# Rescheduling the last experts of the MoE FFN: expert 7's remainder slots are computed during expert 6

A Trainium2 kernel in raw Bass, reviewed for correctness before it was run.

## The reference

~~~python
import numpy as np
import jax
import jax.numpy as jnp
def _softmax(x, axis=-1):
    return jax.nn.softmax(x, axis=axis)
def _gelu(x):
    return jax.nn.gelu(x, approximate=True)
def _silu(x):
    return jax.nn.silu(x)
def _sigmoid(x):
    return jax.nn.sigmoid(x)
def _layernorm(x, axis=-1, eps=1e-05):
    m = jnp.mean(x, axis=axis, keepdims=True)
    v = jnp.var(x, axis=axis, keepdims=True)
    return (x - m) / jnp.sqrt(v + eps)
def _scatter_add(tgt, idx, src, axis=0):
    return tgt.at[idx].add(src)
def _segment_sum(src, seg, n):
    return jax.ops.segment_sum(src, seg, n)
kernel_name = 'mk_xattn_ffn_d1_seqx_r8_f7d8eb'
def setup_inputs(seed: int=0):
    np.random.seed(seed)
    _w = jnp.asarray
    def _rec_inputs():
        import jax
        import jax.numpy as jnp
        _rk = jax.random.key(seed)
        x = 4.136e-05 + 0.9999 * jax.random.normal(jax.random.fold_in(_rk, 1), (32, 56, 128), jnp.float32)
        _lenS = 56 - jax.random.randint(jax.random.fold_in(_rk, 7), (32,), 0, max(1, 56 // 4) + 1, jnp.int32)
        _lenS2 = 1500 - jax.random.randint(jax.random.fold_in(_rk, 8), (32,), 0, max(1, 1500 // 4) + 1, jnp.int32)
        _ctx_1024P = jax.random.normal(jax.random.fold_in(_rk, 11), (32, 16, 128), jnp.float32)
        _ctx_1024c = jax.random.dirichlet(jax.random.fold_in(_rk, 511), 0.3 * jnp.ones((16,), jnp.float32), (32, 1500))
        _ctx_1024t = jnp.einsum('bsk,bkd->bsd', _ctx_1024c, _ctx_1024P)
        _ctx_1024t = _ctx_1024t * jax.lax.rsqrt(jnp.mean(jnp.square(_ctx_1024t)) + 1e-12) * 0.953939
        ctx_1024 = 7.22013e-05 + 1.00017 * (_ctx_1024t + 0.3 * jax.random.normal(jax.random.fold_in(_rk, 611), (32, 1500, 128), jnp.float32))
        _validS = jnp.arange(56)[None, :] < _lenS[:, None]
        _validS2 = jnp.arange(1500)[None, :] < _lenS2[:, None]
        _causal = jnp.tril(jnp.ones((56, 56), dtype=bool))
        mask_BxSxS2_bf1 = jnp.ones((32, 56, 1500), dtype=bool)
        return (x, ctx_1024, mask_BxSxS2_bf1)
    x, ctx_1024, mask_BxSxS2_bf1 = _rec_inputs()
    def _L0_xattn_setup():
        import jax, jax.numpy as jnp
        import numpy as np
        B, T, C, H = (4, 256, 128, 16)
        HD = C // H
        key = jax.random.key(seed)
        ks = jax.random.split(key, 8)
        s = 0.02
        return {'k': jax.random.normal(ks[0], (B, T, C), jnp.float32), 'q': jax.random.normal(ks[1], (B, T, C), jnp.float32), 'v': jax.random.normal(ks[2], (B, T, C), jnp.float32), 'mask': jnp.ones((B, T, T), dtype=bool), 'Wk': jax.random.normal(ks[3], (C, C), jnp.float32) * s, 'bk': jnp.zeros((C,), jnp.float32), 'Wq': jax.random.normal(ks[4], (C, C), jnp.float32) * s, 'bq': jnp.zeros((C,), jnp.float32), 'Wv': jax.random.normal(ks[5], (C, C), jnp.float32) * s, 'bv': jnp.zeros((C,), jnp.float32), 'Wo': jax.random.normal(ks[6], (C, C), jnp.float32) * s, 'bo': jnp.zeros((C,), jnp.float32)}
    _L0_xattn_all = _L0_xattn_setup()
    _L0_xattn_in = {k: v for k, v in _L0_xattn_all.items() if k in ('Wk', 'bk', 'Wq', 'bq', 'Wv', 'bv', 'Wo', 'bo')}
    del _L0_xattn_all
    def _L0_ffn_setup():
        import jax, jax.numpy as jnp
        import numpy as np
        D_MODEL = 128
        FF = 512
        E = 8
        TOP_K = 2
        CAP_FACTOR = 1.25
        B, T = (4, 256)
        def _moe_forward(x, gate_w, gate_b, w1, b1, w2, b2):
            Bb, Tt, d = x.shape
            S = Bb * Tt
            C = int(CAP_FACTOR * S / E)
            xf = x.reshape(S, d)
            logits = xf @ gate_w + gate_b
            probs = jax.nn.softmax(logits, axis=1)
            topk_p, topk_i = jax.lax.top_k(probs, TOP_K)
            topk_pn = topk_p / jnp.sum(topk_p, axis=1, keepdims=True)
            rows = jnp.arange(S)
            w_te = jnp.zeros((S, E), xf.dtype).at[rows[:, None], topk_i].set(topk_pn)
            mask = jnp.zeros((S, E), bool).at[rows[:, None], topk_i].set(True)
            rank = jnp.cumsum(mask.astype(jnp.int32), axis=0)
            slot = jnp.where(mask & (rank <= C), rank - 1, C)
            e_grid = jnp.broadcast_to(jnp.arange(E), (S, E))
            t_grid = jnp.broadcast_to(rows[:, None], (S, E))
            buf = jnp.full((E, C + 1), S, jnp.int32).at[e_grid, slot].set(t_grid)
            idx = buf[:, :C]
            valid = idx < S
            x_pad = jnp.concatenate([xf, jnp.zeros((1, d), xf.dtype)], axis=0)
            xin = x_pad[idx]
            h = jax.nn.relu(jnp.einsum('ecd,edh->ech', xin, w1) + b1[:, None, :])
            out = jnp.einsum('ech,ehd->ecd', h, w2) + b2[:, None, :]
            w_pad = jnp.concatenate([w_te, jnp.zeros((1, E), xf.dtype)], axis=0)
            tok_w = w_pad[idx, jnp.arange(E)[:, None]]
            out = out * jnp.where(valid, tok_w, 0.0)[:, :, None]
            final = jnp.zeros((S + 1, d), xf.dtype).at[idx.reshape(-1)].add(out.reshape(-1, d))[:S]
            return final.reshape(Bb, Tt, d)
        key = jax.random.key(seed)
        ks = jax.random.split(key, 7)
        s = 0.02
        return {'x': jax.random.normal(ks[0], (B, T, D_MODEL), jnp.float32), 'gate_w': jax.random.normal(ks[1], (D_MODEL, E), jnp.float32) * s, 'gate_b': jnp.zeros((E,), jnp.float32), 'w1': jax.random.normal(ks[2], (E, D_MODEL, FF), jnp.float32) * s, 'b1': jnp.zeros((E, FF), jnp.float32), 'w2': jax.random.normal(ks[3], (E, FF, D_MODEL), jnp.float32) * s, 'b2': jnp.zeros((E, D_MODEL), jnp.float32)}
    _L0_ffn_all = _L0_ffn_setup()
    _L0_ffn_in = {k: v for k, v in _L0_ffn_all.items() if k in ('gate_w', 'gate_b', 'w1', 'b1', 'w2', 'b2')}
    del _L0_ffn_all
    return {'x': x, 'ctx_1024': ctx_1024, 'mask_BxSxS2_bf1': mask_BxSxS2_bf1, 'L0_xattn_Wk': _L0_xattn_in['Wk'], 'L0_xattn_bk': _L0_xattn_in['bk'], 'L0_xattn_Wq': _L0_xattn_in['Wq'], 'L0_xattn_bq': _L0_xattn_in['bq'], 'L0_xattn_Wv': _L0_xattn_in['Wv'], 'L0_xattn_bv': _L0_xattn_in['bv'], 'L0_xattn_Wo': _L0_xattn_in['Wo'], 'L0_xattn_bo': _L0_xattn_in['bo'], 'L0_ffn_gate_w': _L0_ffn_in['gate_w'], 'L0_ffn_gate_b': _L0_ffn_in['gate_b'], 'L0_ffn_w1': _L0_ffn_in['w1'], 'L0_ffn_b1': _L0_ffn_in['b1'], 'L0_ffn_w2': _L0_ffn_in['w2'], 'L0_ffn_b2': _L0_ffn_in['b2']}
def reference(x, ctx_1024, mask_BxSxS2_bf1, L0_xattn_Wk, L0_xattn_bk, L0_xattn_Wq, L0_xattn_bq, L0_xattn_Wv, L0_xattn_bv, L0_xattn_Wo, L0_xattn_bo, L0_ffn_gate_w, L0_ffn_gate_b, L0_ffn_w1, L0_ffn_b1, L0_ffn_w2, L0_ffn_b2):
    import jax
    import jax.numpy as jnp
    def _L0_xattn_ref(k, q, v, mask, Wk, bk, Wq, bq, Wv, bv, Wo, bo):
        import jax, jax.numpy as jnp
        import numpy as np
        B, T, C, H = (4, 256, 128, 16)
        HD = C // H
        Bn, Tk, Cn = k.shape
        Tq = q.shape[1]
        hd = Cn // H
        kp = (k @ Wk + bk).reshape(Bn, Tk, H, hd).transpose(0, 2, 1, 3)
        qp = (q @ Wq + bq).reshape(Bn, Tq, H, hd).transpose(0, 2, 1, 3)
        vp = (v @ Wv + bv).reshape(Bn, Tk, H, hd).transpose(0, 2, 1, 3)
        att = jnp.einsum('bhqd,bhkd->bhqk', qp, kp) * (1.0 / jnp.sqrt(jnp.float32(hd)))
        causal = jnp.tril(jnp.ones((Tq, Tk), dtype=bool))
        m = causal[None, None, :, :] & mask[:, None, :, :]
        att = jnp.where(m, att, jnp.float32(-1000000000.0))
        att = jax.nn.softmax(att, axis=-1)
        y = jnp.einsum('bhqk,bhkd->bhqd', att, vp)
        y = y.transpose(0, 2, 1, 3).reshape(Bn, Tq, Cn)
        return y @ Wo + bo
    def _L0_ffn_ref(x, gate_w, gate_b, w1, b1, w2, b2):
        import jax, jax.numpy as jnp
        import numpy as np
        D_MODEL = 128
        FF = 512
        E = 8
        TOP_K = 2
        CAP_FACTOR = 1.25
        B, T = (4, 256)
        def _moe_forward(x, gate_w, gate_b, w1, b1, w2, b2):
            Bb, Tt, d = x.shape
            S = Bb * Tt
            C = int(CAP_FACTOR * S / E)
            xf = x.reshape(S, d)
            logits = xf @ gate_w + gate_b
            probs = jax.nn.softmax(logits, axis=1)
            topk_p, topk_i = jax.lax.top_k(probs, TOP_K)
            topk_pn = topk_p / jnp.sum(topk_p, axis=1, keepdims=True)
            rows = jnp.arange(S)
            w_te = jnp.zeros((S, E), xf.dtype).at[rows[:, None], topk_i].set(topk_pn)
            mask = jnp.zeros((S, E), bool).at[rows[:, None], topk_i].set(True)
            rank = jnp.cumsum(mask.astype(jnp.int32), axis=0)
            slot = jnp.where(mask & (rank <= C), rank - 1, C)
            e_grid = jnp.broadcast_to(jnp.arange(E), (S, E))
            t_grid = jnp.broadcast_to(rows[:, None], (S, E))
            buf = jnp.full((E, C + 1), S, jnp.int32).at[e_grid, slot].set(t_grid)
            idx = buf[:, :C]
            valid = idx < S
            x_pad = jnp.concatenate([xf, jnp.zeros((1, d), xf.dtype)], axis=0)
            xin = x_pad[idx]
            h = jax.nn.relu(jnp.einsum('ecd,edh->ech', xin, w1) + b1[:, None, :])
            out = jnp.einsum('ech,ehd->ecd', h, w2) + b2[:, None, :]
            w_pad = jnp.concatenate([w_te, jnp.zeros((1, E), xf.dtype)], axis=0)
            tok_w = w_pad[idx, jnp.arange(E)[:, None]]
            out = out * jnp.where(valid, tok_w, 0.0)[:, :, None]
            final = jnp.zeros((S + 1, d), xf.dtype).at[idx.reshape(-1)].add(out.reshape(-1, d))[:S]
            return final.reshape(Bb, Tt, d)
        return _moe_forward(x, gate_w, gate_b, w1, b1, w2, b2)
    x = x + _L0_xattn_ref(ctx_1024, _layernorm(x, axis=-1), ctx_1024, mask_BxSxS2_bf1, L0_xattn_Wk, L0_xattn_bk, L0_xattn_Wq, L0_xattn_bq, L0_xattn_Wv, L0_xattn_bv, L0_xattn_Wo, L0_xattn_bo)
    x = x + _L0_ffn_ref(_layernorm(x, axis=-1), L0_ffn_gate_w, L0_ffn_gate_b, L0_ffn_w1, L0_ffn_b1, L0_ffn_w2, L0_ffn_b2)
    return x
_drawn_inputs = setup_inputs
def setup_inputs(seed=0):
    import zlib
    import numpy as np
    out = dict(_drawn_inputs(seed))
    spreads = {'L0_xattn_bk': (0.0, 2.0),
     'L0_xattn_bq': (0.0, 2.0),
     'L0_xattn_bv': (0.0, 0.308),
     'L0_xattn_bo': (0.0, 0.1),
     'L0_ffn_gate_b': (0.0, 0.1),
     'L0_ffn_b1': (0.0, 0.495),
     'L0_ffn_b2': (0.0, 0.1)}
    factors = {'L0_xattn_Wk': 8.0, 'L0_xattn_Wq': 8.0}
    for name, (base, spread) in spreads.items():
        noise = np.random.default_rng([zlib.crc32(name.encode()), seed]).standard_normal(out[name].shape)
        drawn = base * np.exp(spread * noise) if base else spread * noise
        out[name] = jnp.asarray(drawn.astype(out[name].dtype))
    for name, factor in factors.items():
        out[name] = (out[name] * factor).astype(out[name].dtype)
    return out
~~~

## The kernel before

This version passed the check below.

Parts that the change does not touch are left out, as marked.

~~~python
from contextlib import ExitStack
import numpy as np
import concourse.bass as bass
from concourse import mybir
B, S, S2, D = 32, 56, 1500, 128
H, HD = 16, 8
E, FF, TOP_K = 8, 512, 2
CAP = int(1.25 * B * S / E)
FULL, REST, STACK = 2, 32, 4
SLOTS = 128 * FULL + REST
RESTS = E // STACK
HIDS = STACK + 1
PAD = 64
PAIRS = B // 2
GP = 2
GROUPS = PAIRS // GP
GT = GP * 2 * PAD
UNITS = 2 * PAIRS
KEYS = S + 1
HP = H // 2
SLAB, SLABS = 32, 4
SH = SLAB // HD
VW = 2 * (HD + 1)
FC = FF // 128
WEIGHT, TOKEN, LOWER, MEAN, RSTD = D, D + E, D + E + 1, D + E + 2, D + E + 3
REC = D + E + 4
SINGLE = PAIRS - 5
ROUTED = [(0, 1)] + [(n, 2) for n in range(1, SINGLE, 2)] + [(n, 1) for n in range(SINGLE, PAIRS)]
ROUTE_OF = {first + i: r for r, (first, size) in enumerate(ROUTED) for i in range(size)}
LAST_OF = {first + size - 1: r for r, (first, size) in enumerate(ROUTED)}
RANKS_IN = {5: 0} | {last + 4: r for last, r in LAST_OF.items() if 0 < last <= SINGLE}
ZR, ZC = 3, 512
N_DST = TOP_K * PAIRS * 128
FAR = 8192.0
GONE = -1.0e30
CHUNKS = [(0, 8), (8, 5), (13, 3)]
KQ = 4
KCH = 25
N_KCH = S2 // KQ // KCH
WARM_START, WARM_SCATTER, WARM_LANDING = 11, 4, 5
CB_BEFORE, CB_VALID, CB_CAUSAL, CB_BASE, CB_ONE = 128, 256, 384, 384 + S, 384 + S + GP * E
CB = CB_ONE + 128
WQK_LAST, WQK_HEAD, WQK_EXPERT, WQK_TOKEN = 2 * D + 3, 2 * D + 3 + E, 2 * D + 3 + E + SH, 2 * D + 3 + 2 * E + SH
WQK_ROW, WQK_OWN = WQK_TOKEN + PAIRS, WQK_TOKEN + PAIRS + RESTS
WQK = WQK_OWN + RESTS * STACK
OUT = D + E
WVO_GB, WVO_BO = 2 * D + E, 2 * D + E + GP * E
WVO = WVO_BO + D
WG_GATE, WG_CENTRE, WG_BO = D, D + E, 2 * D + E
WG = WG_BO + 1
SCALE = float(1.0 / np.sqrt(np.float32(HD)))
# ... lines 52 to 73 left out
PLACE = bank_order()
# ... lines 75 to 80 left out
def build(nc, x, x_t, ctx_t, ctx, mask, wqk, wvo, wg, consts_b, w1, b1, w2, b2, out):
    f32, bf16, i32, u8 = mybir.dt.float32, mybir.dt.bfloat16, mybir.dt.int32, mybir.dt.uint8
    ALU, ACT, X = mybir.AluOpType, mybir.ActivationFunctionType, mybir.AxisListType.X
    add, sub, mult = ALU.add, ALU.subtract, ALU.mult
    with ExitStack() as stack:
        def sb(name, shape, dt=f32):
            return stack.enter_context(nc.sbuf_tensor(name, shape, dt))
        def sem(name):
            return stack.enter_context(nc.semaphore(name))
        def dram(name, shape, dt=f32):
            return nc.dram_tensor(name, shape, dt, kind="Internal").ap()
# ... lines 92 to 160 left out
        xr = sb("xr", [128, RESTS, REC])
        xgT = sb("xgT", [128, E, SLOTS])
        hid = [sb(f"hid{i}", [128, FC, SLOTS]) for i in range(HIDS)]
        b2w = sb("b2w", [128, FULL, D])
        ow = [sb(f"ow{i}", [128, FULL, D]) for i in range(2)]
        dst_i = [sb(f"dst_i{i}", [128, FULL], i32) for i in range(2)]
        upper = sb("upper", [128, FULL])
        b2_rest = sb("b2_rest", [128, RESTS, D])
        rest_own, rest_upper = sb("rest_own", [128, RESTS, STACK]), sb("rest_upper", [128, RESTS])
        rest_w, rest_i = sb("rest_w", [128, RESTS]), sb("rest_i", [128, RESTS], i32)
        rest_b2w, rest_ow = sb("rest_b2w", [128, RESTS, D]), sb("rest_ow", [128, RESTS, D])
# ... lines 172 to 174 left out
        score_p = stack.enter_context(nc.psum_tensor("score_p", [128, SLABS, 512], f32))
        bank = [score_p[:, i, :] for i in range(SLABS)]
        bank += [stack.enter_context(nc.psum_tensor(f"bank{i}", [128, 512], f32)) for i in range(SLABS, 8)]
        named = dict(zip("EFGH", bank[0:SLABS])) | {b: t[:, :] for b, t in zip("ABCD", bank[4:8])}
        score_v = score_p[:, :, 0:SH * KEYS].rearrange("q i (h k) -> q i h k", k=KEYS)
        x_in = [sem(f"x_in{i}") for i in range(3)]
        ctx_in = [sem(f"ctx_in{i}") for i in range(3)]
        wqk_in, mask_in, wvo_in, wb_in, consts_in, wg_in, xT_in = (
            sem(n) for n in ("wqk_in", "mask_in", "wvo_in", "wb_in", "consts_in", "wg_in", "xT_in"))
        mean_done, slow_dma, slow_step = (
            sem(n) for n in ("mean_done", "slow_dma", "slow_step"))
        slots_cleared, choices_cleared, zeros_done, empties_done = (
            sem(n) for n in ("slots_cleared", "choices_cleared", "zeros_done", "empties_done"))
        passed = {n: sem(f"passed_{n}") for n in ("dve", "pool", "act")}
        const_step, warm_done, one_done, mask_d, mf_d, some_d, bias_done, bias_late, bias_gone, probs_clear, vals_clear = (
            sem(n) for n in ("const_step", "warm_done", "one_done", "mask_d", "mf_d", "some_d", "bias_done", "bias_late", "bias_gone",
                             "probs_clear", "vals_clear"))
        table_in = sem("table_in")
        ident_done, heads_clear, bk_head_done = sem("ident_done"), sem("heads_clear"), sem("bk_head_done")
        flag_step, flag_done, bqs_done = (sem(n) for n in ("flag_step", "flag_done", "bqs_done"))
        gate_clear, gate_w_d, gate_x_d = (sem(n) for n in ("gate_clear", "gate_w_d", "gate_x_d"))
        nb_d, late_step, late_d, den_d, first_d = (sem(n) for n in ("nb_d", "late_step", "late_d", "den_d", "first_d"))
        vals_first, minus_d = sem("vals_first"), sem("minus_d")
        xr_more, sent = sem("xr_more"), sem("sent")
        stat1_d, mv1_d, ve1_d, rs1_d, xn_v, xn_g, xbo_d, keys_first = (
            sem(n) for n in ("stat1_d", "mv1_d", "ve1_d", "rs1_d", "xn_v", "xn_g", "xbo_d", "keys_first"))
        filled = {b: sem(f"filled_{b}") for b in "ABCDEFGH"}
        emptied = {b: sem(f"emptied_{b}") for b in "ABCDEFGH"}
        score_d, max_d, sub_d, rden_d = (sem(n) for n in ("score_d", "max_d", "sub_d", "rden_d"))
        stat2_d, mv2_d, ve2_d, rs2_d = (sem(n) for n in ("stat2_d", "mv2_d", "ve2_d", "rs2_d"))
        logits_d, top_d, top_i_d, onehot_d, ratio_d, weigh_step, weigh_d, taken_d, earlier_d, place, slot_d, token_d, lower_d = (
            sem(n) for n in ("logits_d", "top_d", "top_i_d", "onehot_d", "ratio_d", "weigh_step", "weigh_d", "taken_d", "earlier_d",
                             "place", "slot_d", "token_d", "lower_d"))
        disp_out = sem("disp_out")
        w1_in, w2_in = sem("w1_in"), sem("w2_in")
        xg_in = [sem(f"xg_in{e}") for e in range(E)]
        xgn_d, xrn_d = sem("xgn_d"), sem("xrn_d")
        xgT_d, xgT_ev, up_d, hid_a, hid_v = (sem(n) for n in ("xgT_d", "xgT_ev", "up_d", "hid_a", "hid_v"))
        down_d, b2w_d, upper_d, dst_d, ow_d = (sem(n) for n in ("down_d", "b2w_d", "upper_d", "dst_d", "ow_d"))
        xr_in, xrT_d, xrT_ev, rest_step, rest_set, rest_down_d, rest_ow_d, b2_rest_in = (
            sem(n) for n in ("xr_in", "xrT_d", "xrT_ev", "rest_step", "rest_set", "rest_down_d", "rest_ow_d", "b2_rest_in"))
        comb_out = [sem(f"comb_out{i}") for i in range(2)]
        comb_rest = sem("comb_rest")
        lower_in = sem("lower_in")
        upper_in = [sem(f"upper_in{c}") for c in range(len(CHUNKS))]
# ... lines 220 to 254 left out
        def _(sp):
# ... lines 256 to 267 left out
            for k in range(TOP_K):
                sp.dma_start(choice_d[N_DST // TOP_K * k:N_DST // TOP_K * (k + 1)].rearrange("(p b n) d -> p b (n d)", p=128, n=ZC // D),
                             zeros[:].unsqueeze(1).broadcast_to([128, PAIRS * D // ZC, ZC])).then_inc(choices_cleared, 16)
            sp.dma_start(b1_s[:], b1).then_inc(wb_in, 16)
            sp.dma_start(b2_s[:], b2.partition_broadcast(128).rearrange("p (e d) -> p e d", e=E)).then_inc(wb_in, 16)
            for k, c, e in rest_places():
                sp.dma_start(b2_rest[REST * c:REST * (c + 1), k, :], b2[D * e:D * (e + 1)].partition_broadcast(REST))\
                    .then_inc(b2_rest_in, 16)
            sp.dma_start(w1_s[:], w1v).then_inc(w1_in, 16)
            sp.dma_start(w2_s[:], w2v).then_inc(w2_in, 16)
            sp.wait_ge(disp_out, 16 * TOP_K * PAIRS)
            for e in range(E):
# ... lines 280 to 283 left out
                if e == 0:
                    sp.dma_start(xr[:, 1], slots_d.rearrange("(k c s) r -> k c s r", c=STACK, s=SLOTS)[1, :, 128 * FULL:])\
                        .then_inc(xr_more, 16)
            sp.wait_ge(comb_out[0], 16 * FULL * 4)
            sp.wait_ge(comb_out[1], 16 * FULL * 3)
# ... lines 289 to 298 left out
        def _(pool):
# ... lines 300 to 311 left out
            def keep(tiles):
                n = tiles.stop - tiles.start
                gp.tensor_copy(mf[:, tiles, :], m8[:, tiles, :]).then_inc(mf_d, 1)
                pool.wait_ge(mf_d, 1 if tiles.start == 0 else 2)
                gp.tensor_tensor(mc[:, tiles, :], mf[:, tiles, :], causal.unsqueeze(1).broadcast_to([128, n, S]), mult)\
                    .then_inc(mask_d, 1)
# ... lines 318 to 321 left out
            def normalise(t):
# ... lines 323 to 329 left out
                for n in range(GP * t, GP * (t + 1)):
                    gp.tensor_scalar(xn[:, n, :], xs[:, n, :], rs1[:, n:n + 1], nb1[:, n:n + 1], mult, add).then_inc(xn_g, 1)
            def means():
                pool.wait_ge(flag_done, 1)
                flag = pool.value_load(all_gone[0:1, 0:1], min_val=0, max_val=1)
                with pool.If(flag > 0):
                    gp.memset(key_sum[:], 0.0).then_inc(slow_step, 1)
                    quarters = ctx.rearrange("b (w c k) d -> (b w) c k d", w=KQ, k=KCH)
                    with pool.Fori(0, N_KCH) as c:
# ... lines 339 to 342 left out
                        with pool.Fori(0, KCH) as k:
                            pool.wait_ge(slow_step, c * KCH + k + 1)
                            gp.tensor_tensor(key_sum[:], key_sum[:], keys_c[:, k, :], add).then_inc(slow_step, 1)
                    pool.wait_ge(slow_step, N_KCH * KCH + 1)
                    pool.dma_start(sums_d, key_sum[:]).then_inc(slow_dma, 16)
# ... lines 348 to 350 left out
                    for w in range(KQ):
                        gp.tensor_tensor(mean[:], mean[:], quarter[:, w, :], add).then_inc(slow_step, 1)
                        pool.wait_ge(slow_step, N_KCH * KCH + 2 + w)
                    gp.tensor_scalar(mean[:], mean[:], 1.0 / S2, None, mult).then_inc(slow_step, 1)
                    pool.wait_ge(slow_step, N_KCH * KCH + 2 + KQ)
                pool.sem_inc(mean_done, 1)
            def power2(n):
                pool.wait_ge(mv2_d, n + 1)
                gp.tensor_scalar(ve2[:, n:n + 1], x2[:, n, RSTD:RSTD + 1], 1e-5, None, add).then_inc(ve2_d, 1)
                pool.wait_ge(ve2_d, n + 1)
                gp.tensor_tensor(x2[:, n, RSTD:RSTD + 1], ve2[:, n:n + 1], minus_half[:, 0:1], ALU.pow).then_inc(rs2_d, 1)
            def weigh(r):
# ... lines 363 to 371 left out
                pool.wait_ge(weigh_step, 2 * r + 2)
                gp.tensor_tensor(x2[:, tiles, WEIGHT:WEIGHT + E], shares[:, 0, tiles], shares[:, 1, tiles], add).then_inc(weigh_d, 1)
            def count(r):
                first, size = ROUTED[r]
                pool.wait_ge(taken_d, r + 1)
                for n in range(first, first + size):
                    pool.wait_ge(earlier_d, n + 1)
                    gp.tensor_tensor(earlier[:, n + 1, :], earlier[:, n, :], taken[:, n, :], add).then_inc(earlier_d, 1)
            def scatter(n, k):
                r = ROUTE_OF[n]
# ... lines 382 to 391 left out
                gp.indirect_dma_start(
                    out=slots_d, out_offset=bass.IndirectOffsetOnAxis(ap=slot_i[:, k, n:n + 1], axis=0),
                    in_=x2[:, n, :], in_offset=None, bounds_check=E * SLOTS - 1, oob_is_err=False).then_inc(disp_out, 16)
            def add_bo(t):
                gp.tensor_tensor(x2[:, GP * t:GP * (t + 1), 0:D], xs[:, GP * t:GP * (t + 1), :],
                                 bo_s.unsqueeze(1).broadcast_to([128, GP, D]), add).then_inc(xbo_d, 1)
            power1(0)
            pool.wait_ge(mask_in, 16)
# ... lines 400 to 455 left out
            def send(e, i):
# ... lines 457 to 459 left out
                for t in range(FULL):
                    pool.wait_ge(ow_d, FULL * e + t + 1)
                    scatter_results(ow[i][:, t, :], dst_i[i][:, t:t + 1], comb_out[i])
            def send_rest(k, done):
# ... lines 464 to 473 left out
        def _(act):
# ... lines 475 to 480 left out
            act.wait_ge(one_done, 1)
            sc.activation(rows_kept[:], one_row[0:1, 0:1], ACT.Exp).then_inc(table_in, 1)
            def empty_queries(t):
                wait_filled(act, "q", t)
# ... lines 485 to 498 left out
            def empty_norm(t):
                wait_filled(act, "norm", t)
                sc.activation(xnT[t % 2][:], at("norm", t)[:, 0:GT], ACT.Copy).then_inc(emptied_by("norm", t), 1)
            def copy_values(t, bank_part):
                projected = bank_part.rearrange("k (p h two d) -> k p h two d", p=GP, two=2, d=HD)
# ... lines 504 to 528 left out
            def ratios(n):
                act.wait_ge(top_d, n + 1)
                sc.activation(ratio[:, n:n + 1], top[:, n, 0:1], ACT.Exp, bias=top[:, n, 1:2], scale=-1.0).then_inc(ratio_d, 1)
            def dens(r):
                first, size = ROUTED[r]
                act.wait_ge(ratio_d, first + size)
                sc.activation(den[:, first:first + size], ratio[:, first:first + size], ACT.Copy, bias=1.0).then_inc(den_d, 1)
            act.wait_ge(wqk_in, 16)
            act.wait_ge(bk_head_done, 1)
# ... lines 538 to 540 left out
            act.wait_ge(mask_d, 2)
            sc.activation(bias[:, GP:, 0:S], mc[:, GP:, :], ACT.Copy, bias=GONE, scale=-GONE).then_inc(bias_late, 1)
            empty_keys(1)
            empty_norm(1)
            act.wait_ge(gate_clear, 1)
            wait_filled(act, "gates", 0)
            sc.activation(gate_c[:, 0:E], at("gates", 0)[:, 0:E], ACT.Copy).then_inc(emptied_by("gates", 0), 1)
            exponential(0)
            wait_filled(act, "mean", 0)
            for i in range(3):
                act.wait_ge(ctx_in[i], 16)
            sc.activation(ctxT[:, :, S], at("mean", 0)[:, 0:B], ACT.Copy).then_inc(emptied_by("mean", 0), 1)
            empty_queries(1)
            act.wait_ge(vals_clear, 3)
# ... lines 555 to 559 left out
            sc.activation(wvo_s[:, 2 * D:2 * D + E], at("gate_w", 0)[:, 0:E], ACT.Copy)
            sc.activation(gate_bo[:], at("gate_w", 0)[:, E:E + 1], ACT.Copy).then_inc(emptied_by("gate_w", 0), 1)
            exponential(1)
            empty_keys(2)
            wait_filled(act, "gate_x", 0)
            wait_emptied(act, "gate_w", 0)
            sc.activation(gate_xT[:], at("gate_x", 0), ACT.Identity, bias=gate_bo[:]).then_inc(emptied_by("gate_x", 0), 1)
            empty_queries(2)
            exponential(2)
# ... lines 569 to 571 left out
            for n in range(4, PAIRS):
# ... lines 573 to 582 left out
                if n % 2 == 0:
                    empty_y(n - 2)
                    if g + 1 < GROUPS:
                        empty_keys(g + 1)
                else:
                    empty_y(n - 2)
                    if g + 1 < GROUPS:
# ... lines 590 to 597 left out
            for n in range(PAIRS - 3, PAIRS):
                ratios(n)
                dens(ROUTE_OF[n])
            act.wait_ge(wb_in, 32)
            act.wait_ge(disp_out, 16 * TOP_K * PAIRS)
            by_expert = slots_d.rearrange("(k c s) r -> k c s r", c=STACK, s=SLOTS)[:, :, 128 * FULL:]
            act.dma_start(xr[:, 0], by_expert[0]).then_inc(xr_in, 16)
            def empty_rest(k):
                act.wait_ge(xrT_d, k + 1)
                part = bank[6][:, 0:128] if k == 0 else bank[5][:, 2 * 128:3 * 128]
                sc.activation(xgT[:, STACK * k:STACK * (k + 1), 128 * FULL:SLOTS], part.rearrange("d (e r) -> d e r", r=REST), ACT.Copy)\
                    .then_inc(xrT_ev, 1)
            def expert(e, i):
                act.wait_ge(xgT_d, e + 1)
                if e == 1:
                    empty_rest(1)
                sc.activation(xgT[:, e, 0:128 * FULL], bank[4 + i][:, 0:128 * FULL], ACT.Copy).then_inc(xgT_ev, 1)
                if e == 0:
                    empty_rest(0)
                for f in (0, 2):
                    act.wait_ge(up_d, FC * e + f + 1)
                    sc.activation(hid[e % HIDS][:, f, :], bank[f][:, 0:SLOTS], ACT.Relu, bias=b1_s[:, e, f:f + 1])\
                        .then_inc(hid_a, 1)
            for e in range(E):
                expert(e, e % 2)
            for c in (0, 2):
                store(act, c)
        @block.vector
        def _(dve):
            ve = nc.vector
            def moments(t):
                dve.wait_ge(x_tile_in(t), 16)
                for n in range(GP * t, GP * (t + 1)):
                    ve.bn_stats(stat1[:, n, :], xs[:, n, :]).then_inc(stat1_d, 1)
            def spread(t):
                dve.wait_ge(stat1_d, GP * (t + 1))
                hold(dve, passed["dve"])
                for n in range(GP * t, GP * (t + 1)):
                    ve.bn_aggr(mv1[:, n, :], stat1[:, n, :]).then_inc(mv1_d, 1)
                dve.wait_ge(mv1_d, GP * (t + 1))
                pairs = slice(GP * t, GP * (t + 1))
                ve.tensor_scalar(ve1[:, pairs], mv1[:, pairs, 1], 1e-5, None, add).then_inc(ve1_d, 1)
                if t > 0:
                    ve.tensor_scalar(minus1[:, pairs], mv1[:, pairs, 0], -1.0, None, mult).then_inc(minus_d, 1)
# ... lines 642 to 680 left out
            def residual(n):
                dve.wait_ge(xbo_d, n // GP + 1)
                dve.wait_ge(gate_x_d, 1)
                wait_filled(dve, "out", n)
                ve.tensor_tensor(x2[:, n, 0:OUT], x2[:, n, 0:OUT], at("out", n)[:, 0:OUT], add).then_inc(emptied_by("out", n), 1)
                wait_emptied(dve, "out", n)
                ve.bn_stats(stat2[:, n, :], x2[:, n, 0:D]).then_inc(stat2_d, 1)
                dve.wait_ge(stat2_d, n + 1)
                ve.bn_aggr(x2[:, n, MEAN:RSTD + 1], stat2[:, n, :]).then_inc(mv2_d, 1)
            def choose(n):
# ... lines 691 to 693 left out
                dve.wait_ge(logits_d, n + 1)
                ve.max(top[:, n, :], logits[:, n, :]).then_inc(top_d, 1)
                dve.wait_ge(top_d, n + 1)
                ve.max_index(top_i[:, n, :], top[:, n, :], logits[:, n, :]).then_inc(top_i_d, 1)
                if n in LAST_OF:
# ... lines 699 to 705 left out
                    dve.wait_ge(onehot_d, r + 1)
                    ve.tensor_tensor(taken[:, tiles], onehot[:, 0, tiles], onehot[:, 1, tiles], add).then_inc(taken_d, 1)
                    ve.tensor_tensor(x2[:, tiles, LOWER], top_i[:, tiles, 0], top_i[:, tiles, 1], ALU.min).then_inc(lower_d, 1)
            def slots(r):
# ... lines 710 to 715 left out
                dve.wait_ge(place, 2 * r + 1)
                ve.scalar_tensor_tensor(slot_e[:, tiles], over[:, tiles], FAR, rank, mult, add).then_inc(emptied_by("rank", r), 1)
                wait_emptied(dve, "rank", r)
                ve.tensor_tensor(slot_k[:, :, tiles], onehot[:, :, tiles],
# ... lines 720 to 767 left out
            any_kept(slice(0, GP), 0)
            ve.tensor_scalar(bias[:, 0:GP, 0:S], mc[:, 0:GP, :], -1.0, -GONE, add, mult).then_inc(bias_done, 1)
            dve.wait_ge(some_d, 1)
            ve.tensor_scalar(bias[:, 0:GP, S], some[:, 0:GP], GONE, None, mult).then_inc(bias_done, 1)
            wait_filled(dve, "q", 0)
            dve.wait_ge(bqs_done, 1)
            hold(dve, passed["dve"])
            ve.tensor_scalar(queries[0][:], at("q", 0)[:, 0:GT], SCALE, bqs[:], mult, add).then_inc(emptied_by("q", 0), 1)
            spread(1)
            maxima(0)
            subtract(0)
            any_kept(slice(GP, PAIRS), 1)
            dve.wait_ge(some_d, 2)
            ve.tensor_scalar(bias[:, GP:, S], some[:, GP:], GONE, None, mult).then_inc(bias_gone, 1)
            flag()
            maxima(1)
# ... lines 784 to 841 left out
            def set_rest():
                dve.wait_ge(b2_rest_in, 16 * E)
                for k in range(RESTS):
                    first = WEIGHT + STACK * k
                    ve.tensor_tensor(rest_own[:, k, :], xr[:, k, first:first + STACK], own_expert[:, k, :], mult)\
                        .then_inc(rest_step, 1)
                ve.tensor_tensor(rest_upper[:], xr[:, :, LOWER], row_expert, ALU.is_lt).then_inc(rest_step, 1)
                dve.wait_ge(rest_step, RESTS + 1)
                ve.reduce_sum(rest_w[:], rest_own[:], X).then_inc(rest_step, 1)
                ve.scalar_tensor_tensor(rest_i[:], rest_upper[:], float(PAIRS * 128), xr[:, :, TOKEN], mult, add)\
                    .then_inc(rest_set, 1)
                dve.wait_ge(rest_step, RESTS + 2)
# ... lines 854 to 856 left out
                dve.wait_ge(xg_in[e], 16)
                hold(dve, passed["dve"])
                for t in range(FULL):
                    ve.tensor_scalar(xg[:, e, t, 0:D], xg[:, e, t, 0:D], xg[:, e, t, MEAN:MEAN + 1], xg[:, e, t, RSTD:RSTD + 1],
                                     sub, mult).then_inc(xgn_d, 1)
            def normalise_rest(k):
                dve.wait_ge(xr_in if k == 0 else xr_more, 16)
                hold(dve, passed["dve"])
                ve.tensor_scalar(xr[:, k, 0:D], xr[:, k, 0:D], xr[:, k, MEAN:MEAN + 1], xr[:, k, RSTD:RSTD + 1],
                                 sub, mult).then_inc(xrn_d, 1)
            def weigh_rest(k, done):
                dve.wait_ge(rest_down_d, done)
                dve.wait_ge(rest_step, RESTS + 3)
                ve.scalar_tensor_tensor(rest_ow[:, k, :], down_rest(k), rest_w[:, k:k + 1], rest_b2w[:, k, :], mult, add).then_inc(rest_ow_d, 1)
            def expert(e, i):
                if e + 1 < E:
                    normalise_slots(e + 1)
                if e == 0:
                    normalise_rest(1)
                for f in (1, 3):
                    dve.wait_ge(up_d, FC * e + f + 1)
                    ve.tensor_scalar(hid[e % HIDS][:, f, :], bank[f][:, 0:SLOTS], b1_s[:, e, f:f + 1], 0.0, add, ALU.max)\
                        .then_inc(hid_v, 1)
                dve.wait_ge(xg_in[e], 16)
                wait(dve, comb_out[i], 16 * FULL * (e // 2))
                ve.tensor_scalar(upper[:], xg[:, e, :, LOWER], e - 0.5, float(PAIRS * 128), ALU.is_lt, mult)\
                    .then_inc(upper_d, 1)
                dve.wait_ge(upper_d, e + 1)
                ve.tensor_tensor(dst_i[i][:], upper[:], xg[:, e, :, TOKEN], add).then_inc(dst_d, 1)
                wait(dve, ow_d, FULL * e)
                ve.tensor_tensor(b2w[:], b2_s[:, e, :].unsqueeze(1).broadcast_to([128, FULL, D]),
                                 xg[:, e, :, WEIGHT + e].unsqueeze(2).broadcast_to([128, FULL, D]), mult).then_inc(b2w_d, 1)
                dve.wait_ge(b2w_d, e + 1)
                if e == STACK:
                    weigh_rest(0, 1)
                if e == E - 1:
                    weigh_rest(1, 2)
                for t in range(FULL):
                    dve.wait_ge(down_d, FULL * e + (t + 1 if e == E - 1 else FULL))
                    ve.scalar_tensor_tensor(ow[i][:, t, :], down(e, t), xg[:, e, t, WEIGHT + e:WEIGHT + e + 1], b2w[:, t, :],
                                            mult, add).then_inc(ow_d, 1)
            normalise_slots(0)
            normalise_rest(0)
            dve.wait_ge(wb_in, 32)
            for e in range(E):
                expert(e, e % 2)
                if e == 0:
                    set_rest()
            dve.wait_ge(lower_in, 16)
            for c, (n, size) in enumerate(CHUNKS):
                tiles = x2[:, n:n + size, 0:D]
                ve.tensor_tensor(tiles, tiles, chosen[:, 0, n:n + size, :], add).then_inc(lower_add, 1)
            for c, (n, size) in enumerate(CHUNKS):
                dve.wait_ge(upper_in[c], 16)
                dve.wait_ge(lower_add, c + 1)
                tiles = x2[:, n:n + size, 0:D]
                ve.tensor_tensor(tiles, tiles, chosen[:, 1, n:n + size, :], add).then_inc(out_d, 1)
        @block.tensor
        def _(pe):
            mm, tr = nc.tensor.matmul, nc.tensor.transpose
            def take(kind, t):
                b, i = PLACE[kind, t]
                wait(pe, emptied[b], i)
                return named[b]
            def fills(kind, t):
                return filled[PLACE[kind, t][0]]
            def keep_warm(n, to=bank[0]):
                for _ in range(n):
                    mm(to, warm[:, 0:128], warm[:], start=True, stop=True)
            def norm(t):
                if t == 0:
                    pe.wait_ge(xn_v, GP)
                else:
                    pe.wait_ge(xn_g, GP * t)
                to = take("norm", t)
# ... lines 932 to 934 left out
            def project_queries(t):
                wait_emptied(pe, "norm", t)
                mm(take("q", t)[:, 0:GT], wqk_s[:, 0:D], xnT[t % 2][:], start=True, stop=True).then_inc(fills("q", t), 1)
            def project_keys(t):
                pe.wait_ge(tile_in(ctx_in, t), 16)
                mm(take("k", t)[:, 0:2 * GP * S], wqk_s[:, D:2 * D], ctxT[:, 2 * GP * t:2 * GP * (t + 1), 0:S],
                   start=True, stop=True).then_inc(fills("k", t), 1)
            def values(t):
                wait_emptied(pe, "mean", 0)
# ... lines 944 to 957 left out
            def scores(n):
# ... lines 959 to 972 left out
                if n == 0 or n == 1:
                    wait_emptied(pe, "k" if n else "q", 0)
                elif n % GP == 0:
                    wait_emptied(pe, "k", t)
# ... lines 977 to 999 left out
            def mix(n):
# ... lines 1001 to 1005 left out
                else:
                    wait_emptied(pe, "v", 0 if t == 1 else t)
                to = take("mix", n)
                for hp in range(HP):
# ... lines 1010 to 1017 left out
            def output(n):
# ... lines 1019 to 1021 left out
                mm(take("out", n)[:, 0:OUT], yT[:, 128 * (n % GP):128 * (n % GP + 1)], wvo_s[:, D:D + OUT],
                   start=True, stop=True).then_inc(fills("out", n), 1)
            def ranks(r):
                first, size = ROUTED[r]
# ... lines 1026 to 1035 left out
                mm(to, valid, earlier[:, known, :].unsqueeze(1).broadcast_to([128, size, E]), start=False, stop=True,
                   skip_group_check=True).then_inc(fills("rank", r), 1)
            def gates_centred():
                pe.wait_ge(wg_in, 16)
# ... lines 1040 to 1076 left out
            pe.wait_ge(some_d, 2)
            mm(take("kept", 0)[0:1, 0:PAIRS], valid[:, 0:1], some[:], start=True, stop=True).then_inc(fills("kept", 0), 1)
            gates_centred()
            transpose_probs(0)
# ... lines 1081 to 1109 left out
            for n in range(5, PAIRS):
# ... lines 1111 to 1114 left out
                if n % 2:
# ... lines 1116 to 1123 left out
                    if g + 1 < GROUPS:
                        values(g + 1)
                else:
                    turn_y(n - 2)
                    if g + 1 < GROUPS:
# ... lines 1129 to 1137 left out
            output(PAIRS - 2)
            turn_y(PAIRS - 1)
            output(PAIRS - 1)
            for n in range(PAIRS - 3, PAIRS):
                ranks(ROUTE_OF[n])
            wait_emptied(pe, "q", GROUPS - 1)
            def transpose_slots(e, i):
                pe.wait_ge(xgn_d, FULL * (e + 1))
                wait(pe, xgT_ev, e - 1)
                if e == STACK + 2:
                    pe.wait_ge(rest_ow_d, 1)
                for t in range(FULL):
                    last = tr(bank[4 + i][:, 128 * t:128 * (t + 1)], xg[:, e, t, 0:D], ident[:])
                last.then_inc(xgT_d, 1)
            def transpose_rest(k):
                pe.wait_ge(xrn_d, k + 1)
                part = bank[6][:, 0:128] if k == 0 else bank[5][:, 2 * 128:3 * 128]
                tr(part, xr[:, k, 0:D], ident[:]).then_inc(xrT_d, 1)
            def rest(k, experts):
                for f in range(FC):
                    if experts.stop == E:
                        relu_done(E - 1, f)
                    for c, e in enumerate(experts):
                        last = mm(down_rest(k)[REST * c:REST * (c + 1), :], hid[e % HIDS][:, f, 128 * FULL:SLOTS],
                                  w2_s[:, e, f, :], start=(f == 0), stop=(f == FC - 1), skip_group_check=True)
                last.then_inc(rest_down_d, 1)
            def relu_done(e, f):
                pe.wait_ge(hid_v if f % 2 else hid_a, 2 * e + 1 + f // 2)
            def expert(e, i):
                if e == 0:
                    pe.wait_ge(w1_in, 16)
                    pe.wait_ge(xrT_ev, 1)
                if e == STACK:
                    pe.wait_ge(xrT_ev, 2)
                pe.wait_ge(xgT_ev, e + 1)
                wait(pe, hid_a, 2 * e)
                wait(pe, hid_v, 2 * e)
                for f in range(FC):
                    mm(bank[f][:, 0:SLOTS], w1_s[:, e, 128 * f:128 * (f + 1)], xgT[:, e, :], start=True, stop=True)\
                        .then_inc(up_d, 1)
                if e == 0:
                    transpose_rest(1)
                if e + 1 < E:
                    transpose_slots(e + 1, 1 - i)
                if e == STACK:
                    rest(0, range(STACK))
                if e == E - 1:
                    pe.wait_ge(ow_d, FULL * (e - 1))
                    rest(1, range(STACK, E))
                if e == 0:
                    pe.wait_ge(w2_in, 16)
                wait(pe, ow_d, FULL * (e - 1))
                if e < E - 1:
                    for f in range(FC):
                        relu_done(e, f)
                        for t in range(FULL):
                            last = mm(down(e, t), hid[e % HIDS][:, f, 128 * t:128 * (t + 1)], w2_s[:, e, f, :],
                                      start=(f == 0 and t == 0), stop=(f == FC - 1), skip_group_check=True)
                            if f == FC - 1:
                                last.then_inc(down_d, 1)
                else:
                    for t in range(FULL):
                        for f in range(FC):
                            last = mm(down(e, t), hid[e % HIDS][:, f, 128 * t:128 * (t + 1)], w2_s[:, e, f, :],
                                      start=(f == 0), stop=(f == FC - 1))
                        last.then_inc(down_d, 1)
            for i in range(TOP_K * 3):
                pe.wait_ge(sent, i + 1)
                keep_warm(WARM_SCATTER, named["A"])
            pe.wait_ge(disp_out, 16 * TOP_K * PAIRS)
            keep_warm(WARM_LANDING)
            transpose_slots(0, 0)
            transpose_rest(0)
            for e in range(E):
                expert(e, e % 2)
def kernel(x, ctx_1024, mask_BxSxS2_bf1, L0_xattn_Wk, L0_xattn_bk, L0_xattn_Wq, L0_xattn_bq, L0_xattn_Wv,
           L0_xattn_bv, L0_xattn_Wo, L0_xattn_bo, L0_ffn_gate_w, L0_ffn_gate_b, L0_ffn_w1, L0_ffn_b1,
           L0_ffn_w2, L0_ffn_b2):
    import concourse.bacc as bacc
    from concourse.bass_utils import run_bass_kernel_spmd
    def by_pair(a):
        a = np.asarray(a)
# ... lines 1220 to 1226 left out
    row_ok = p % PAD < S
    base = SLOTS * np.arange(E)[None, :]
    wqk = np.concatenate([np.asarray(L0_xattn_Wq), np.asarray(L0_xattn_Wk), np.asarray(L0_xattn_bq)[:, None],
                          np.asarray(L0_xattn_bk)[:, None], np.asarray(L0_xattn_bv)[:, None],
                          np.where(row_ok, base + CAP - 0.5, -FAR), p % SLAB // HD == np.arange(SH)[None, :],
                          np.broadcast_to(np.arange(E)[None, :], (128, E)),
                          p * PAIRS + np.arange(PAIRS)[None, :],
                          STACK * np.arange(RESTS)[None, :] + p // REST - 0.5,
                          np.tile(p // REST == np.arange(STACK)[None, :], (1, RESTS))], 1).astype(np.float32)
    wvo = np.concatenate([np.asarray(L0_xattn_Wv), np.asarray(L0_xattn_Wo), np.zeros((128, E)),
                          np.broadcast_to(np.tile(np.asarray(L0_ffn_gate_b), GP), (128, GP * E)),
# ... lines 1238 to 1240 left out
    consts_b = np.concatenate([p == c, (c > p) & row_ok, (c >= 0) & row_ok, np.arange(S)[None, :] <= p % PAD,
                               np.broadcast_to(np.tile(base, GP), (128, GP * E)), np.ones((128, 128))], 1)\
# ... lines 1243 to 1253 left out
    for name, a in arrays.items():
        a = np.ascontiguousarray(a)
        feed[f"{name}_in"] = a
        ins.append(nc.dram_tensor(f"{name}_in", a.shape, mybir.dt.from_np(a.dtype), kind="ExternalInput").ap())
    out = nc.dram_tensor("out", (128, PAIRS, D), mybir.dt.float32, kind="ExternalOutput").ap()
# ... lines 1259 to 1262 left out
~~~

## The change

The change shortens the tail of the expert loop. The last expert's 32 remainder columns go through the up projection beside expert 6, in columns 288 to 320 of the same four PSUM banks. ScalarE and VectorE apply their ReLU into `hid[2]` under the new semaphores `hid_ra` and `hid_rv`. The second stacked remainder product `rest(1, ...)` and its weighting then run at the end of expert 6, so expert 7 handles only its 256 full slots.

~~~diff
--- before.py
+++ after.py
@@ -194,9 +194,9 @@
         flag_step, flag_done, bqs_done = (sem(n) for n in ("flag_step", "flag_done", "bqs_done"))
         gate_clear, gate_w_d, gate_x_d = (sem(n) for n in ("gate_clear", "gate_w_d", "gate_x_d"))
         nb_d, late_step, late_d, den_d, first_d = (sem(n) for n in ("nb_d", "late_step", "late_d", "den_d", "first_d"))
         vals_first, minus_d = sem("vals_first"), sem("minus_d")
-        xr_more, sent = sem("xr_more"), sem("sent")
+        xr_more, sent, hid_ra, hid_rv = (sem(n) for n in ("xr_more", "sent", "hid_ra", "hid_rv"))
         stat1_d, mv1_d, ve1_d, rs1_d, xn_v, xn_g, xbo_d, keys_first = (
             sem(n) for n in ("stat1_d", "mv1_d", "ve1_d", "rs1_d", "xn_v", "xn_g", "xbo_d", "keys_first"))
         filled = {b: sem(f"filled_{b}") for b in "ABCDEFGH"}
         emptied = {b: sem(f"emptied_{b}") for b in "ABCDEFGH"}
@@ -615,10 +615,13 @@
                 if e == 0:
                     empty_rest(0)
                 for f in (0, 2):
                     act.wait_ge(up_d, FC * e + f + 1)
-                    sc.activation(hid[e % HIDS][:, f, :], bank[f][:, 0:SLOTS], ACT.Relu, bias=b1_s[:, e, f:f + 1])\
-                        .then_inc(hid_a, 1)
+                    part = slice(0, 128 * FULL if e == E - 1 else SLOTS)
+                    sc.activation(hid[e % HIDS][:, f, part], bank[f][:, part], ACT.Relu, bias=b1_s[:, e, f:f + 1]).then_inc(hid_a, 1)
+                    if e == E - 2:
+                        sc.activation(hid[(E - 1) % HIDS][:, f, 128 * FULL:SLOTS], bank[f][:, SLOTS:SLOTS + REST], ACT.Relu,
+                                      bias=b1_s[:, E - 1, f:f + 1]).then_inc(hid_ra, 1)
             for e in range(E):
                 expert(e, e % 2)
             for c in (0, 2):
                 store(act, c)
@@ -874,10 +877,14 @@
                 if e == 0:
                     normalise_rest(1)
                 for f in (1, 3):
                     dve.wait_ge(up_d, FC * e + f + 1)
-                    ve.tensor_scalar(hid[e % HIDS][:, f, :], bank[f][:, 0:SLOTS], b1_s[:, e, f:f + 1], 0.0, add, ALU.max)\
+                    part = slice(0, 128 * FULL if e == E - 1 else SLOTS)
+                    ve.tensor_scalar(hid[e % HIDS][:, f, part], bank[f][:, part], b1_s[:, e, f:f + 1], 0.0, add, ALU.max)\
                         .then_inc(hid_v, 1)
+                    if e == E - 2:
+                        ve.tensor_scalar(hid[(E - 1) % HIDS][:, f, 128 * FULL:SLOTS], bank[f][:, SLOTS:SLOTS + REST],
+                                         b1_s[:, E - 1, f:f + 1], 0.0, add, ALU.max).then_inc(hid_rv, 1)
                 dve.wait_ge(xg_in[e], 16)
                 wait(dve, comb_out[i], 16 * FULL * (e // 2))
                 ve.tensor_scalar(upper[:], xg[:, e, :, LOWER], e - 0.5, float(PAIRS * 128), ALU.is_lt, mult)\
                     .then_inc(upper_d, 1)
@@ -888,10 +895,8 @@
                                  xg[:, e, :, WEIGHT + e].unsqueeze(2).broadcast_to([128, FULL, D]), mult).then_inc(b2w_d, 1)
                 dve.wait_ge(b2w_d, e + 1)
                 if e == STACK:
                     weigh_rest(0, 1)
-                if e == E - 1:
-                    weigh_rest(1, 2)
                 for t in range(FULL):
                     dve.wait_ge(down_d, FULL * e + (t + 1 if e == E - 1 else FULL))
                     ve.scalar_tensor_tensor(ow[i][:, t, :], down(e, t), xg[:, e, t, WEIGHT + e:WEIGHT + e + 1], b2w[:, t, :],
                                             mult, add).then_inc(ow_d, 1)
@@ -901,8 +906,10 @@
             for e in range(E):
                 expert(e, e % 2)
                 if e == 0:
                     set_rest()
+                if e == E - 2:
+                    weigh_rest(1, 2)
             dve.wait_ge(lower_in, 16)
             for c, (n, size) in enumerate(CHUNKS):
                 tiles = x2[:, n:n + size, 0:D]
                 ve.tensor_tensor(tiles, tiles, chosen[:, 0, n:n + size, :], add).then_inc(lower_add, 1)
@@ -1155,9 +1162,10 @@
                 tr(part, xr[:, k, 0:D], ident[:]).then_inc(xrT_d, 1)
             def rest(k, experts):
                 for f in range(FC):
                     if experts.stop == E:
-                        relu_done(E - 1, f)
+                        relu_done(E - 2, f)
+                        pe.wait_ge(hid_rv if f % 2 else hid_ra, 1 + f // 2)
                     for c, e in enumerate(experts):
                         last = mm(down_rest(k)[REST * c:REST * (c + 1), :], hid[e % HIDS][:, f, 128 * FULL:SLOTS],
                                   w2_s[:, e, f, :], start=(f == 0), stop=(f == FC - 1), skip_group_check=True)
                 last.then_inc(rest_down_d, 1)
@@ -1171,20 +1179,24 @@
                     pe.wait_ge(xrT_ev, 2)
                 pe.wait_ge(xgT_ev, e + 1)
                 wait(pe, hid_a, 2 * e)
                 wait(pe, hid_v, 2 * e)
+                if e == E - 1:
+                    pe.wait_ge(hid_ra, 2)
+                    pe.wait_ge(hid_rv, 2)
                 for f in range(FC):
-                    mm(bank[f][:, 0:SLOTS], w1_s[:, e, 128 * f:128 * (f + 1)], xgT[:, e, :], start=True, stop=True)\
-                        .then_inc(up_d, 1)
+                    part = slice(0, 128 * FULL if e == E - 1 else SLOTS)
+                    last = mm(bank[f][:, part], w1_s[:, e, 128 * f:128 * (f + 1)], xgT[:, e, part], start=True, stop=True)
+                    if e == E - 2:
+                        last = mm(bank[f][:, SLOTS:SLOTS + REST], w1_s[:, E - 1, 128 * f:128 * (f + 1)],
+                                  xgT[:, E - 1, 128 * FULL:SLOTS], start=True, stop=True, skip_group_check=True)
+                    last.then_inc(up_d, 1)
                 if e == 0:
                     transpose_rest(1)
                 if e + 1 < E:
                     transpose_slots(e + 1, 1 - i)
                 if e == STACK:
                     rest(0, range(STACK))
-                if e == E - 1:
-                    pe.wait_ge(ow_d, FULL * (e - 1))
-                    rest(1, range(STACK, E))
                 if e == 0:
                     pe.wait_ge(w2_in, 16)
                 wait(pe, ow_d, FULL * (e - 1))
                 if e < E - 1:
@@ -1194,8 +1206,11 @@
                             last = mm(down(e, t), hid[e % HIDS][:, f, 128 * t:128 * (t + 1)], w2_s[:, e, f, :],
                                       start=(f == 0 and t == 0), stop=(f == FC - 1), skip_group_check=True)
                             if f == FC - 1:
                                 last.then_inc(down_d, 1)
+                    if e == E - 2:
+                        pe.wait_ge(ow_d, FULL * e)
+                        rest(1, range(STACK, E))
                 else:
                     for t in range(FULL):
                         for f in range(FC):
                             last = mm(down(e, t), hid[e % HIDS][:, f, 128 * t:128 * (t + 1)], w2_s[:, e, f, :],
~~~

## The check

The check is the build for the chip, then a run in the instruction-level simulator with its race detector on. The run must end, and the outputs must be finite and agree with the reference within bounds. The ways it can end:

A. it passes
B. a data race: two accesses to the same memory (SBUF, PSUM or DRAM) that nothing orders, a PSUM bank conflict among them
C. a semaphore race: a wait that different increments can meet, or an increment or clear that is not ordered with a wait and can change what the wait sees
D. deadlock or hang: instructions wait on each other for ever, whether the build finds the cycle, the simulator stops, or the run times out
E. NaN or inf turns up in an output or on the way
F. wrong values: finite, but they differ from the reference by more than the check allows
G. a read of memory that was never written or still holds another tile's data, or an access out of bounds
H. the build refuses the kernel: no space, an operand or instruction that the hardware rules do not allow, or a check of the builder such as low-precision accumulation
I. the chip stops the program with an error

## The review, before the run

**1. `hid` in expert 7 (least trust).** Expert 7 uses `hid[7 % 5]`, which is `hid[2]`. ScalarE writes f = 0 and 2 of columns 0:256 and raises `hid_a` to 15 and 16. VectorE writes f = 1 and 3 and raises `hid_v` to 15 and 16. PE reads them in the `else` branch: `mm(down(e, t), hid[e % HIDS][:, f, 128 * t:128 * (t + 1)], ...)`.

That branch has no `relu_done`. Before the change it was covered indirectly. `rest(1, range(STACK, E))` ran earlier in the same expert and called `relu_done(E - 1, f)` for all four f, so PE had already waited for `hid_a` ≥ 16 and `hid_v` ≥ 16.

Now `rest(1)` runs in expert 6 and calls `relu_done(E - 2, f)`, which waits for 13 and 14. Listing every PE wait in expert 7:
- `xgT_ev` ≥ 8
- `hid_a` ≥ 14 and `hid_v` ≥ 14, from `wait(pe, hid_a, 2 * e)` and its twin
- `hid_ra` ≥ 2 and `hid_rv` ≥ 2
- `ow_d` ≥ 12

None of these can follow expert 7's ReLUs, because those ReLUs wait on `up_d` ≥ 29 to 32, which PE raises after these waits (`ow_d` ≥ 12 already belongs to expert 5). No transpose or rest product stands between the up and down matmuls any more. PE therefore issues the down product directly after the fourth up matmul. It reads `hid[2][:, f, 0:256]` while ScalarE and VectorE write it, with no edge between them. The stale contents are expert 2's activations, which are finite, so the values would also be wrong. The race detector should report the unordered SBUF read and write.

**2. Up banks 0 to 3.** Columns 288:320 lie inside the 512-column bank. The second `start=True` clears written-bits over the bank but keeps the data, as the Trainium skill's PSUM page states. The first group is a single finished matmul, so nothing is lost. `up_d` is raised by the later matmul, so readers do not collide with it. Before reuse by expert 7, PE waits for `hid_a`, `hid_v`, `hid_ra` and `hid_rv`. Safe.

**3. Remainder part of `hid[2]`.** Its old reader is `rest(0)` in expert 4, ahead of expert 6's up matmuls on PE. The new writers wait for `up_d` ≥ 25 + f. `rest(1)` waits for `hid_ra`/`hid_rv` ≥ 1 + f//2. Expert 7's ReLUs now write only 0:256, so they do not overwrite it. Safe.

**4. `xgT[:, 7, 256:288]`.** `empty_rest(1)` writes it, and PE waited for `xrT_ev` ≥ 2 at expert 4. Safe.

**5. Bank of `down_rest(1)`.** Its definition is not shown. The required `ow_d` value is unchanged: `FULL * 6` = 12 equals the old `FULL * (7 - 1)`, which points to the bank expert 5's down product left. If it were bank 5, moving it ahead of `xgT_ev` ≥ 8 would collide with ScalarE's evacuation; that is a smaller doubt in the same class. The old code let expert 7's down matmuls run while VectorE read `down_rest(1)`, so those banks should already be distinct.

**6. Counts and deadlock.** `hid_ra` and `hid_rv` reach 2 each, `up_d` still reaches 32, and `rest_down_d` and `rest_ow_d` reach 2. VectorE finishes expert 6, then waits for `rest_down_d` ≥ 2. Of `ow_d`, PE needs only ≥ 12 from expert 5 to reach `rest(1)`; its ReLU waits there are met by work that ScalarE and VectorE do in expert 6 before VectorE's wait. There is no cycle, and every wait has one fixed set of increments.

**7. Shapes and build.** The output and the moving operand of the split matmuls are 256 or 32 columns wide, and the bias slices are `[128, 1]`. `skip_group_check` is set on the second group. No new large buffers are allocated.

Chances: A 2%, B 93%, C 1%, D 1%, E 0.5%, F 1.5%, G 0.5%, H 0.5%, I 0%.

Forecast: B.

## The result

The version failed with a data race.

~~~text
RaceCondition: Single-core race (core 0)
WRITE(hid2) without proper synchronization with prior op READ(hid2) which is PE instruction #909, but this WRITE is only synchronized with PE instructions through #905.
Prior Instruction I-3391 :  PE Matmult wait:S[ow_d]>=12 out=[dt.float32@bank4_set:[[512, 128], [1, 128]]] in=[dt.float32@w2_s_set+3584:[[4096, 128], [1, 128]], dt.float32@hid2_set:[[1152, 128], [1, 128]]] start_tensor_calc=True stop_tensor_calc=False tile_size=(128, 128) tile_position=(0, 0) 
Current Instruction I-1147 : ACT Activation wait:S[up_d]>=29 out=[dt.float32@hid2_set:[[1152, 128], [1, 256]]] in=[dt.float32@score_p_set:[[2048, 128], [1, 256]], dt.float32@b1_s_set+28:[[32, 128], [1, 1]], 1, 0] func=ActivationFunctionType.Relu  update:S[hid_a]++1
~~~

## The repair

A later version passed the same check. Against the failing version:

~~~diff
--- before.py
+++ after.py
@@ -1207,18 +1207,20 @@
                                       start=(f == 0 and t == 0), stop=(f == FC - 1), skip_group_check=True)
                             if f == FC - 1:
                                 last.then_inc(down_d, 1)
                     if e == E - 2:
                         pe.wait_ge(ow_d, FULL * e)
                         rest(1, range(STACK, E))
                 else:
                     for t in range(FULL):
                         for f in range(FC):
+                            if t == 0:
+                                relu_done(e, f)
                             last = mm(down(e, t), hid[e % HIDS][:, f, 128 * t:128 * (t + 1)], w2_s[:, e, f, :],
                                       start=(f == 0), stop=(f == FC - 1))
                         last.then_inc(down_d, 1)
             for i in range(TOP_K * 3):
                 pe.wait_ge(sent, i + 1)
                 keep_warm(WARM_SCATTER, named["A"])
             pe.wait_ge(disp_out, 16 * TOP_K * PAIRS)
             keep_warm(WARM_LANDING)
             transpose_slots(0, 0)
~~~

## Why

**Fault.** In the final branch of PE's `expert`, the down product of expert 7 reads `hid[e % HIDS][:, f, 128 * t:128 * (t + 1)]` with no wait on the ReLUs that fill it. `7 % 5` is 2, so the tensor is `hid2`.

Before the change the wait was there, but inside another function. `rest(1, range(STACK, E))` ran in expert 7 just ahead of that branch and called `relu_done(E - 1, f)` for all four f. That made PE wait for `hid_a` and `hid_v` to reach 15 and then 16. The change moved the call into expert 6 and turned it into `relu_done(E - 2, f)`, which waits for 13 and 14. The down product lost its only guard.

**PE waits left in expert 7.**
- `xgT_ev` ≥ 8
- `hid_a` and `hid_v` ≥ 14
- `hid_ra` and `hid_rv` ≥ 2
- `ow_d` ≥ 12

The ReLUs of expert 7's 256 full slots wait for `up_d` ≥ 29 to 32, which PE raises only after all but the last of these. `ow_d` ≥ 12 is met by expert 5's results. `hid_ra` and `hid_rv` cover expert 7's remainder columns, 256:288, alone. None of the waits implies that a ReLU of columns 0:256 has run.

**The message.**
- The current instruction is ScalarE's ReLU. `up_d` ≥ 29 is `FC * 7 + 0 + 1`, `b1_s_set+28` is expert 7 with f = 0, and the output is the first 256 columns of `hid2`.
- The prior instruction is a PE matmul with `w2_s_set+3584`. 3584 is 7 × 512, again expert 7 with f = 0. It reads the first 128 columns of `hid2`, so t = 0, and carries the wait `ow_d` ≥ 12. This is the first down matmul.
- The ReLU is ordered only behind PE instruction #905, while the read is #909. The gap of four fits the four up matmuls at #905 to #908, with the f = 0 one raising `up_d` to 29.

In the order in which the tool took the two, the read came first. The tool therefore words it as a write after an unordered read, although the intended order is write, then read. A read that comes first finds what columns 0:128 held before, which by the code are expert 2's activations, since `2 % 5` is also 2.

**Repair.** The two lines `if t == 0:` and `relu_done(e, f)` are the whole repair. For e = 7 they wait for `hid_a` ≥ 15 and 16 at f = 0 and 2, and for `hid_v` ≥ 15 and 16 at f = 1 and 3, each before the first down matmul that reads that f. The t = 1 trips need no wait of their own, because PE has already passed those values.

This cures the fault: the read now follows the write it needs. The rest of that hunk is unchanged context. The bank sharing, `hid_ra`, `hid_rv` and the early `rest(1)` stay as they were and pass in the later version.

**Not settled.** Only the first race is reported. That f = 1 and f = 3, written by VectorE, raced as well follows from the code, not from a message. How far the outputs would have been off is not shown either.

## On a chip

Yes, it can do harm; whether it does in a given run depends on the timing of the engines. By the code, PE may multiply expert 7's `w2` by expert 2's old or half-overwritten activations, and that product goes on through `ow` to the output with no error raised. This rests on the code and on the Trainium skill's architecture page ("Trainium Architecture — The Big Picture"), which says the engines run in parallel and synchronise only through semaphores; no chip run is shown.

## The review in hindsight

The review was right on the letter, the buffer and the lines. The deciding step was to ask what had guarded the down product of expert 7 before the change. It found "That branch has no `relu_done`" and traced the cover to `relu_done(E - 1, f)` inside `rest`. It then listed every remaining PE wait with its number, 14 against the needed 15 and 16. The reported pair, ScalarE's ReLU of expert 7 and PE's first down matmul, is one of the pairs it predicted.

It kept one smaller doubt, that `down_rest(1)` might share bank 5 with ScalarE's evacuation. `down_rest` is in the lines left out. The later version keeps `rest(1)` in the same place and passes, so that run showed no clash there.

## What to carry to other kernels

When a block that contains waits is moved to an earlier trip or renumbered, list the later instructions that relied on those waits, not only the block's own operands. For each reader left behind, write down the semaphore value it needs and the highest value its engine has still waited for; here 15 and 16 were needed and 14 was left. A loop's last trip with its own branch deserves this count separately, because the general branch may carry a wait that the special one does not.
